# A change to a kernel

A Trainium2 kernel in raw Bass. Each change is traced through the code before it is run; then its result is given, and at the end why.

## The inputs

From the reference program:

~~~python
kernel_name = 'mk_flamingo_gated_d1_seqx_r4_2f8323'
~~~

The reference program's inputs, by name, type and shape:

~~~text
x: float32 [16, 128, 1024]
ctx_4096: float32 [16, 128, 1024]
g_xattn: float32 [1]
g_ffn: float32 [1]
L0_xattn_Wq: float32 [1024, 1024]
L0_xattn_bq: float32 [1024]
L0_xattn_Wk: float32 [1024, 1024]
L0_xattn_bk: float32 [1024]
L0_ffn_A_w: float32 [512, 1024]
L0_ffn_B_w: float32 [1024, 512]
L0_ffn_Wq_w: float32 [16, 1024]
L0_ffn_keys: float32 [64, 16]
~~~

## The kernel

This version passes the check below. Parts that the changes do not touch are left out, as marked.

~~~python
import concourse.bass as bass
from concourse import mybir
from contextlib import ExitStack
class SelfSync:
    def __init__(self, eng, sem):
        self.eng, self.sem, self.n = eng, sem, 0
    def restart(self):
        self.eng.sem_clear(self.sem)
        self.n = 0
    def done(self, ins):
        self.n += 1
        ins.then_inc(self.sem, 1)
        self.eng.wait_ge(self.sem, self.n)
def gated_xattn_moe(nc, x, x_t, ctx, ctx_t, smalls, ident_d, wq_d, wk_d, a_t, b_t, router_w, keys_t, out):
    f32, f32r, i32 = mybir.dt.float32, mybir.dt.float32r, mybir.dt.int32
    ALU, ACT, AX = mybir.AluOpType, mybir.ActivationFunctionType, mybir.AxisListType
    P = 128
    T, D = x.shape
    KD = D // P
    GT = 512
    NG = T // GT
    JB = GT // P
    NT = T // P
    H2 = D // 2
    NB = b_t.shape[0]
    KB = NB // P
    NE = keys_t.shape[1]
    RANK = NB // NE
    RD = keys_t.shape[0]
    ZC = NB // 2 + NE // 2
    SCALE = float(D) ** -0.5
    SCALING = 32 / 16
    EPS = 1e-5
    LOW = -3e38
    MAGIC = float(0x5F3759DF)
    x1_d = nc.dram_tensor("x1_scratch", (T, D), f32, kind="Internal").ap()
    ctx_mgr = ExitStack()
    with ctx_mgr:
        def sem(name):
            return ctx_mgr.enter_context(nc.semaphore(name))
        def persistent(name, shape, dt):
            return ctx_mgr.enter_context(nc.sbuf_tensor(name, shape, dt))
        class Region:
            def __init__(self):
                self.stack = ExitStack()
            def tensor(self, name, shape, dt):
                return self.stack.enter_context(nc.sbuf_tensor(name, shape, dt))
            def again(self):
                self.stack.close()
                self.stack = ExitStack()
        ident = persistent("ident", [P, P], f32)
        ones = persistent("ones", [P, P], f32)
        small = persistent("small", [P, 2 * KD + 2], f32)
        bq_c, bk_c = small[:, 0:KD], small[:, KD:2 * KD]
        tanh_g = persistent("tanh_g", [P, 2], f32)
        neg_mean_w = persistent("neg_mean_w", [P, KD], f32)
        bn = persistent("bn", [P, 12], f32)
        mv = persistent("mv", [P, 2], f32)
        uk = persistent("uk", [P, KD + 1], f32)
        kb_part = persistent("kb_part", [P, 1], f32)
        kb_junk = persistent("kb_junk", [P, KD], f32)
        c_cols = persistent("c_cols", [P, JB], f32)
        rs = persistent("rs", [P, 4, JB], f32)
        rstd = rs[:, 0, 0:1]
        mv2 = persistent("mv2", [P, JB, 2], f32)
        ln2 = persistent("ln2", [P, 2, NT], f32)
        row_max = persistent("row_max", [P, 1], f32)
        neg_max = persistent("neg_max", [P, 2], f32)
        row_sum = persistent("row_sum", [P, 2], f32)
        att_scale = persistent("att_scale", [P, 2], f32)
        top8 = persistent("top8", [P, 16], f32)
        neg_top = persistent("neg_top", [P, 1], f32)
        gate_sum = persistent("gate_sum", [P, 2], f32)
        gate_scale = persistent("gate_scale", [P, 4], f32)
        acc_u = persistent("acc_u", [P, D], f32)
        v_bc = persistent("v_bc", [P, D], f32)
        r_m = Region()
# ... lines 78 to 85 left out
        ct = r_3.tensor("ct", [P, 2, KD, GT], f32r)
        ct_raw = r_3.tensor("ct_raw", [P, KD, GT], f32)
# ... lines 88 to 90 left out
        xnt = r_3.tensor("xnt", [P, 2, KD, P], f32r)
# ... lines 92 to 96 left out
        logits = r_2.tensor("logits", [P, 2, P], f32)
# ... lines 98 to 113 left out
        art = r_m.tensor("art", [P, 2, KD, 2, ZC], f32r)
# ... lines 115 to 117 left out
        ps = ctx_mgr.enter_context(nc.psum_tensor("ps", [P, 8, 512], f32))
# ... lines 119 to 122 left out
        mean_done, wq_hi, wq_lo = sem("mean_done"), sem("wq_hi"), sem("wq_lo")
        wk_hi, wk_lo, wk_used = sem("wk_hi"), sem("wk_lo"), sem("wk_used")
        u_acc, v_acc = sem("u_acc"), sem("v_acc")
        mt_done, mt_hi, mt_lo = sem("mt_done"), sem("mt_hi"), sem("mt_lo")
        uv_ready, uv_done, uk_set, v_set = sem("uv_ready"), sem("uv_done"), sem("uk_set"), sem("v_set")
        ct_in = [sem(f"ct_in{i}") for i in range(2)]
        ct_hi, ct_lo = sem("ct_hi"), [sem(f"ct_lo{i}") for i in range(2)]
        g_done, g_set = sem("g_done"), sem("g_set")
        xt_in = sem("xt_in")
        x_in = [sem(f"x_in{i}") for i in range(JB)]
        c_in = [sem(f"c_in{i}") for i in range(JB)]
        c_done, sc_done, cb_set = sem("c_done"), sem("sc_done"), sem("cb_set")
        max_done, exp_done = sem("max_done"), sem("exp_done")
        at_done, at_hi, at_lo = sem("at_done"), sem("at_hi"), sem("at_lo")
        cn_hi, cn_lo = sem("cn_hi"), sem("cn_lo")
        att_done, x1_done, x1_stats = sem("att_done"), sem("x1_done"), sem("x1_stats")
        x1_st = [sem(f"x1_st{i}") for i in range(JB)]
        a_in = [sem(f"a_in{i}") for i in range(2)]
        b_in = [sem(f"b_in{i}") for i in range(2)]
        r_done, ar_hi, ar_lo, ar_pool, b_hi, b_lo = (
            sem(n) for n in ("r_done", "ar_hi", "ar_lo", "ar_pool", "b_hi", "b_lo"))
        POOL_A = (2, 5, 7)
        DVE_A = tuple(k for k in range(KD) if k not in POOL_A)
        x1_in = [sem(f"x1_in{i}") for i in range(4)]
        ln2_set, xn_set = sem("ln2_set"), sem("xn_set")
# ... lines 148 to 154 left out
        def wait_wk_used(eng, n):
            half, k = divmod(n, KD)
            if k == KD - 1:
                eng.wait_ge(mt_done, 8 * (half + 1))
            else:
                eng.wait_ge(wk_used, n - half + 1)
        def f(ap):
            return ap.bitcast(f32)
        @block.sync
        def _(sp):
            def load_wk(n):
                if n >= 2:
                    sp.wait_ge(wk_lo, n - 1)
                    sp.wait_ge(v_acc, n - 1)
                half, k = divmod(n, KD)
                sp.dma_start(wk_raw[:, n % 2, :], wk_d[k * P:(k + 1) * P, half * H2:(half + 1) * H2])\
                    .then_inc(wk_in[n % 2], 16)
# ... lines 172 to 183 left out
            def load_ct(g, h):
                sp.dma_start(ct_raw[:, h * 4:(h + 1) * 4, :],
                             ctx_t[h * H2:(h + 1) * H2, bass.ds(g * GT, GT)].rearrange("(k p) t -> p k t", p=P))\
                    .then_inc(ct_in[h], 16)
# ... lines 188 to 192 left out
            def load_xt(g):
                sp.dma_start(xt[:], x_t[:, bass.ds(g * GT, GT)].rearrange("(k p) t -> p k t", p=P))\
                    .then_inc(xt_in, 16)
            def load_c(g, j):
                sp.dma_start(c_nat[:, j, :], ctx[bass.ds(g * GT + j * P, P), :]).then_inc(c_in[j], 16)
            def load_x(g, j):
                sp.dma_start(x_nat[:, j, :], x[bass.ds(g * GT + j * P, P), :]).then_inc(x_in[j], 16)
            for j in range(JB):
                load_c(0, j)
            load_xt(0)
            sp.wait_ge(v_acc, 2 * KD)
            sp.dma_start(rw[:], router_w).then_inc(rk_in, 16)
            sp.dma_start(kt[:], keys_t).then_inc(rk_in, 16)
            for h in range(2):
                sp.wait_ge(ct_lo[h], 4)
                load_ct(1, h)
            for j in range(JB):
                load_x(0, j)
            def group(g, more_ct, between=None):
                if more_ct:
                    for h in range(2):
                        sp.wait_ge(ct_lo[h], g * 4 + 8)
                        load_ct(g + 2, h)
                sp.wait_ge(sc_done, g * JB + JB)
                load_xt(g + 1)
                for j in range(JB):
                    sp.wait_ge(cn_lo, g * JB + (j + 1))
                    load_c(g + 1, j)
                    if between and j == JB - 1:
                        between()
                    sp.wait_ge(x1_done, g * JB + (j + 1))
                    sp.dma_start(x1_d[bass.ds(g * GT + j * P, P), :], x_nat[:, j, :]).then_inc(x1_st[j], 16)
                    if j >= 1:
                        sp.wait_ge(x1_st[j - 1], g * 16 + 16)
                        sp.wait_ge(x1_stats, g * JB + j)
                        load_x(g + 1, j - 1)
                sp.wait_ge(x1_st[JB - 1], g * 16 + 16)
                sp.wait_ge(x1_stats, g * JB + JB)
                load_x(g + 1, JB - 1)
            def load_x1(t, slot):
                sp.dma_start(x1[slot][:], x1_d[bass.ds(t * P, P), :]).then_inc(x1_in[slot], 16)
            def load_first_weights():
                sp.wait_ge(g_done, NG * KD)
                for h in range(2):
                    if h == 1:
                        load_x1(0, 0)
                    sp.dma_start(at_raw[:, 4 * h:4 * h + 4, :],
                                 a_t[h * H2:(h + 1) * H2, :].rearrange("(k p) n -> p k n", p=P))\
                        .then_inc(a_in[h], 16)
                load_x1(1, 1)
# ... lines 243 to 251 left out
            def store_out(t, u):
                sp.wait_ge(fin_set, t + 1)
                sp.dma_start(out[bass.ds(t * P, P), :], x1[u][:]).then_inc(out_st[u], 16)
            def next_tile(t, u, n):
                sp.wait_ge(out_st[u], n)
                load_x1(t + 4, u)
            for j in range(JB):
                sp.wait_ge(x1_done, (NG - 1) * JB + j + 1)
                sp.dma_start(x1_d[(NG - 1) * GT + j * P:(NG - 1) * GT + (j + 1) * P, :], x_nat[:, j, :])\
                    .then_inc(x1_st[j], 16)
                store_out(j, j)
                next_tile(j, j, 16)
            for j in range(JB):
                sp.wait_ge(x1_st[j], 16 * NG)
            with sp.Fori(0, 2) as i:
                for w in range(4):
# ... lines 268 to 277 left out
        @block.gpsimd
        def _(pool):
            pool.memset(ones[:], 1.0).then_inc(ones_set, 1)
            def split_ct(g, k):
                pool.wait_ge(ct_hi, g * KD + (k + 1))
                nc.gpsimd.tensor_tensor(ct[:, 1, k, :], ct_raw[:, k, :], f(ct[:, 0, k, :]), ALU.subtract)\
                    .then_inc(ct_lo[1], 1)
            for n in range(2 * KD):
                pool.wait_ge(wk_hi, n + 1)
                nc.gpsimd.tensor_tensor(wk[:, n % 2, 1, :], wk_raw[:, n % 2, :], f(wk[:, n % 2, 0, :]),
                                        ALU.subtract).then_inc(wk_lo, 1)
                if n - (KD + 2) >= 4:
                    split_ct(0, n - (KD + 2))
            for k in (KD - 2, KD - 1):
                split_ct(0, k)
            def split_c(g, j):
                pool.wait_ge(cn_hi, g * JB + (j + 1))
                nc.gpsimd.tensor_tensor(cn[:, 1, :], c_nat[:, j, :], f(cn[:, 0, :]), ALU.subtract)\
                    .then_inc(cn_lo, 1)
            with pool.Fori(0, NG - 1) as g:
                for k in range(KD // 2, KD):
                    split_ct(g + 1, k)
                for j in range(JB):
                    split_c(g, j)
            for k in POOL_A:
                pool.wait_ge(ar_hi, k + 2)
                nc.gpsimd.tensor_tensor(art[:, 1, k, :, 0:NB // 2],
                                        at_raw[:, k, :].rearrange("p (c n) -> p c n", c=2),
                                        f(art[:, 0, k, :, 0:NB // 2]), ALU.subtract).then_inc(ar_pool, 1)
            split_c(NG - 1, 0)
            for k in range(KB):
                pool.wait_ge(b_hi, k + 1)
                nc.gpsimd.tensor_tensor(bt[:, 1, k, :], bt_raw[:, k, :], f(bt[:, 0, k, :]), ALU.subtract)\
                    .then_inc(b_lo, 1)
            for j in range(1, JB):
                split_c(NG - 1, j)
        @block.scalar
        def _(act):
# ... lines 316 to 319 left out
            def split_wk(n):
                act.wait_ge(wk_in[n % 2], 16 * (n // 2 + 1))
                if n >= 2:
                    wait_wk_used(act, n - 2)
                nc.scalar.activation(wk[:, n % 2, 0, :], wk_raw[:, n % 2, :], ACT.Copy).then_inc(wk_hi, 1)
            def evac_mt(p, b):
                act.wait_ge(mt_done, 8 * p + b + 1)
                nc.scalar.activation(mt[:, 0, 4 * p + b % 4, (b // 4) * H2:(b // 4 + 1) * H2], ps[:, b, :],
                                     ACT.Copy).then_inc(mt_hi, 1)
# ... lines 329 to 340 left out
            def split_ct(g, k):
                act.wait_ge(ct_in[k // 4], g * 16 + 16)
                nc.scalar.activation(ct[:, 0, k, :], ct_raw[:, k, :], ACT.Copy).then_inc(ct_hi, 1)
            for n in range(KD + 2, 2 * KD):
                split_wk(n)
# ... lines 346 to 350 left out
            def evac_g(g, i):
                act.wait_ge(g_done, g * KD + (i + 1))
                nc.scalar.activation(gbuf[:, i, :], ps[:, i % 2, :], ACT.Identity, bias=uk[:, i:i + 1])\
                    .then_inc(g_set, 1)
# ... lines 355 to 359 left out
            def exp(g, j):
                act.wait_ge(max_done, g * JB + (j + 1))
                nc.scalar.activation(probs[:, j % 2, :], logits[:, j % 2, :], ACT.Exp,
                                     bias=neg_max[:, j % 2:j % 2 + 1], scale=SCALE,
                                     accum_out=row_sum[:, j % 2:j % 2 + 1]).then_inc(exp_done, 1)
            def split_at(g, j):
                act.wait_ge(at_done, g * JB + (j + 1))
                nc.scalar.activation(at[:, 0, :], ps[:, 7, j * P:(j + 1) * P], ACT.Copy).then_inc(at_hi, 1)
            def split_c(g, j):
                act.wait_ge(c_in[j], g * 16 + 16)
                if j > 0:
                    act.wait_ge(att_done, g * JB + j)
                nc.scalar.activation(cn[:, 0, :], c_nat[:, j, :], ACT.Copy).then_inc(cn_hi, 1)
            def evac_c(g):
                act.wait_ge(sc_done, g * JB + JB)
                nc.scalar.activation(c_bc[:], ps[:, 4, :], ACT.Identity, bias=uk[:, KD:KD + 1]).then_inc(cb_set, 1)
# ... lines 376 to 390 left out
            def split_a(k):
                act.wait_ge(a_in[k // 4], 16)
                nc.scalar.activation(art[:, 0, k, :, 0:NB // 2], at_raw[:, k, :].rearrange("p (c n) -> p c n", c=2),
                                     ACT.Copy).then_inc(ar_hi, 1)
            def split_b(k):
                act.wait_ge(b_in[k // (KB // 2)], 16)
                nc.scalar.activation(bt[:, 0, k, :], bt_raw[:, k, :], ACT.Copy).then_inc(b_hi, 1)
            def normalize(t, u, n):
                act.wait_ge(x1_in[u], n)
                nc.scalar.activation(xn[:], x1[u][:], ACT.Identity, bias=ln2[:, 1, bass.ds(t, 1)],
                                     scale=ln2[:, 0, bass.ds(t, 1)]).then_inc(xn_set, 1)
            def split_xt(s):
                for h in range(2):
                    act.wait_ge(xt_done, s * 2 + (h + 1))
                    nc.scalar.activation(xnt[:, 0, 4 * h:4 * h + 4, :].rearrange("p k t -> p (k t)"),
                                         ps[:, 2 + h, :], ACT.Copy).then_inc(xt_hi, 1)
            def split_zt(s, to=zgt):
                act.wait_ge(zt_done, s + 1)
                nc.scalar.activation(to[:, 0, :, :].rearrange("p k t -> p (k t)"), ps[:, 4, :], ACT.Copy)\
                    .then_inc(zt_hi, 1)
            def exp_top(s):
                act.wait_ge(top_done, s + 1)
                nc.scalar.activation(sc[:, 3, :], sc[:, 0, :], ACT.Exp, bias=neg_top[:]).then_inc(e_done, 1)
# ... lines 414 to 418 left out
            for k in range(KD // 2):
                split_a(k)
            act.wait_ge(ln2_set, NG - 1)
            normalize(0, 0, 16)
            evac_c(last_g)
            for k in range(KD // 2, KD):
                if k == KD // 2 + 1:
                    split_xt(0)
                split_a(k)
            split_c(last_g, 0)
            normalize(1, 1, 16)
            exp(last_g, 0)
            for k in range(KB):
                split_b(k)
            exp_top(0)
            split_xt(1)
            for s in range(1, JB + 1):
                j = s - 1
                split_zt(s - 1)
                split_at(last_g, j)
                if j + 1 < JB:
                    exp(last_g, j + 1)
                normalize(s + 1, (s + 1) % 4, 16 * ((s + 1) // 4 + 1))
                if j + 1 < JB:
                    split_c(last_g, j + 1)
                exp_top(s)
                split_xt(s + 1)
            def tile(s, u, n):
                split_zt(s - 1)
                normalize(s + 1, u, n)
                exp_top(s)
                split_xt(s + 1)
            with act.Fori(0, 2) as i:
                for w in range(4):
                    if w == 2:
                        act.wait_ge(ln2_set, i + 3)
                    tile(i * 4 + (w + 5), (w + 2) % 4, i * 16 + 16 * ((w + 6) // 4 + 1))
            for s in range(NT - 3, NT - 1):
# ... lines 457 to 461 left out
        def _(dve):
            own = SelfSync(dve, dve_self)
            def tt(out_, a, b, op):
                return nc.vector.tensor_tensor(out_, a, b, op)
            def row_stats(src, to=mv[:]):
                nc.vector.bn_stats(bn[:, 0:6], src[:, 0:H2])
                own.done(nc.vector.bn_stats(bn[:, 6:12], src[:, H2:D]))
                return nc.vector.bn_aggr(to, bn[:])
            def rstd_of(var, w):
                y, v, h, a = (rs[:, c, 0:w] for c in range(4))
                nc.vector.tensor_scalar(h, var, -0.5, -0.5 * EPS, ALU.mult, ALU.add)
                own.done(nc.vector.tensor_scalar(v, var, EPS, None, ALU.add))
                own.done(nc.vector.tensor_scalar(a.bitcast(i32), v.bitcast(i32), 1, None, ALU.logical_shift_right))
                own.done(nc.vector.tensor_scalar(y.bitcast(i32), a.bitcast(i32), -1.0, MAGIC, ALU.mult, ALU.add))
                for step in range(3):
                    if w == 1:
                        own.done(nc.vector.scalar_tensor_tensor(a, y, h, y, ALU.mult, ALU.mult))
                    else:
                        own.done(tt(a, y, y, ALU.mult))
                        own.done(tt(a, a, h, ALU.mult))
                    own.done(nc.vector.scalar_tensor_tensor(y, a, 1.5, y, ALU.add, ALU.mult))
            def add_to_v(n):
                half, k = divmod(n, KD)
                dve.wait_ge(wk_in[n % 2], 16 * (n // 2 + 1))
                if n > 0:
                    dve.wait_ge(v_acc, n)
                vh = v_bc[:, half * H2:(half + 1) * H2]
                raw = wk_raw[:, n % 2, :]
                if k == 0:
                    nc.vector.tensor_scalar(vh, raw, bq_c[:, 0:1], None, ALU.mult).then_inc(v_acc, 1)
                else:
                    nc.vector.scalar_tensor_tensor(vh, raw, bq_c[:, k:k + 1], vh, ALU.mult, ALU.add)\
                        .then_inc(v_acc, 1)
            def evac_mt(p, b):
                dve.wait_ge(mt_hi, 8 * p + b + 1)
                cols = slice((b // 4) * H2, (b // 4 + 1) * H2)
                tt(mt[:, 1, 4 * p + b % 4, cols], ps[:, b, :], f(mt[:, 0, 4 * p + b % 4, cols]), ALU.subtract)\
                    .then_inc(mt_lo, 1)
            for k in range(KD):
# ... lines 501 to 510 left out
                for h in range(2):
                    dve.wait_ge(wq_hi, 2 * k + h + 1)
                    cols = slice(h * H2, (h + 1) * H2)
                    nc.vector.scalar_tensor_tensor(wq[:, 1, k, cols], raw[:, cols], neg_mean_w[:, k:k + 1],
                                                   f(wq[:, 0, k, cols]), ALU.add, ALU.subtract).then_inc(wq_lo, 1)
                if k == 0:
                    nc.vector.tensor_scalar(acc_u[:], raw, bk_c[:, 0:1], None, ALU.mult).then_inc(u_acc, 1)
                else:
                    nc.vector.scalar_tensor_tensor(acc_u[:], raw, bk_c[:, k:k + 1], acc_u[:],
                                                   ALU.mult, ALU.add).then_inc(u_acc, 1)
                dve.wait_ge(u_acc, k + 1)
            own.done(nc.vector.tensor_tensor(kb_junk[:], bq_c, bk_c, ALU.mult))
            own.done(nc.vector.tensor_reduce(kb_part[:], kb_junk[:], AX.X, ALU.add))
            own.done(row_stats(acc_u))
            own.done(nc.vector.tensor_scalar(acc_u[:], acc_u[:], mv[:, 0:1], None, ALU.subtract))
            add_to_v(KD)
            for b in range(8):
                evac_mt(0, b)
                if b == 3:
                    add_to_v(KD + 1)
            def split_ct(g, k):
                dve.wait_ge(ct_hi, g * KD + (k + 1))
                tt(ct[:, 1, k, :], ct_raw[:, k, :], f(ct[:, 0, k, :]), ALU.subtract).then_inc(ct_lo[0], 1)
            for n in range(KD + 2, 2 * KD):
                add_to_v(n)
                if n - (KD + 2) < KD // 2:
                    split_ct(0, n - (KD + 2))
            dve.wait_ge(v_acc, 2 * KD)
            nc.vector.tensor_copy(kb_junk[:, 0:1], kb_part[:]).then_inc(uv_ready, 1)
            for b in range(8):
                evac_mt(1, b)
            dve.wait_ge(uv_done, 1)
            own.done(nc.vector.tensor_copy(v_bc[:].rearrange("p (h n) -> p h n", h=2), ps[:, 5:7, :]))
            def c_column(g, j):
                dve.wait_ge(c_in[j], g * 16 + 16)
                if not (isinstance(g, int) and g == 0 and j == 0):
                    dve.wait_ge(c_done, g * JB + j)
                nc.vector.scalar_tensor_tensor(acc_u[:], c_nat[:, j, :], 1.0, v_bc[:], ALU.mult, ALU.mult,
                                               accum_out=c_cols[:, j:j + 1]).then_inc(c_done, 1)
            for j in range(JB):
                c_column(0, j)
            def softmax_head(g, j):
                dve.wait_ge(x_in[j], g * 16 + 16)
                own.done(row_stats(x_nat[:, j, :]))
                rstd_of(mv[:, 1:2], 1)
                if j == 0:
                    dve.wait_ge(cb_set, g + 1)
                if j >= 2:
                    dve.wait_ge(exp_done, g * JB + (j - 1))
                own.done(nc.vector.scalar_tensor_tensor(
                    logits[:, j % 2, :], ps[:, 7, j * P:(j + 1) * P], rstd,
                    c_bc[:, j * P:(j + 1) * P], ALU.mult, ALU.add))
                own.done(nc.vector.tensor_reduce(row_max[:], logits[:, j % 2, :], AX.X, ALU.max))
                nc.vector.tensor_scalar(neg_max[:, j % 2:j % 2 + 1], row_max[:], -SCALE, None, ALU.mult)\
                    .then_inc(max_done, 1)
            def split_at(g, j):
                dve.wait_ge(at_hi, g * JB + (j + 1))
                tt(at[:, 1, :], ps[:, 7, j * P:(j + 1) * P], f(at[:, 0, :]), ALU.subtract).then_inc(at_lo, 1)
                own.done(nc.vector.reciprocal(att_scale[:, 0:1], row_sum[:, j % 2:j % 2 + 1]))
                own.done(tt(att_scale[:, 1:2], att_scale[:, 0:1], tanh_g[:, 0:1], ALU.mult))
            def add_attended(g, j, bank):
                dve.wait_ge(att_done, g * JB + (j + 1))
                xj = x_nat[:, j, :].rearrange("p (h n) -> p h n", h=2)
                nc.vector.scalar_tensor_tensor(xj, ps[:, bank:bank + 2, :], att_scale[:, 1:2], xj,
                                               ALU.mult, ALU.add).then_inc(x1_done, 1)
                dve.wait_ge(x1_done, g * JB + (j + 1))
                row_stats(x_nat[:, j, :], mv2[:, j, :]).then_inc(x1_stats, 1)
                dve.wait_ge(x1_stats, g * JB + (j + 1))
            def group_norms(g):
                rstd_of(mv2[:, :, 1], JB)
                nc.vector.tensor_copy(ln2[:, 0, bass.ds(g * JB, JB)], rs[:, 0, :])
                nc.vector.scalar_tensor_tensor(ln2[:, 1, bass.ds(g * JB, JB)], mv2[:, :, 0], -1.0, rs[:, 0, :],
                                               ALU.mult, ALU.mult).then_inc(ln2_set, 1)
                dve.wait_ge(ln2_set, g + 1)
            dve.wait_ge(tanh_done, 1)
            with dve.Fori(0, NG - 1) as g:
                own.restart()
                for k in range(KD // 2):
                    split_ct(g + 1, k)
                softmax_head(g, 0)
                for j in range(JB):
                    split_at(g, j)
                    if j + 1 < JB:
                        softmax_head(g, j + 1)
                    if j >= 1:
                        c_column(g + 1, j - 1)
                    if j == JB - 1:
                        c_column(g + 1, j)
                    add_attended(g, j, 5)
                group_norms(g)
            own.restart()
            def split_a(k):
                dve.wait_ge(ar_hi, k + 2)
                tt(art[:, 1, k, :, 0:NB // 2], at_raw[:, k, :].rearrange("p (c n) -> p c n", c=2),
                   f(art[:, 0, k, :, 0:NB // 2]), ALU.subtract).then_inc(ar_lo, 1)
            def split_xt(s):
                for h in range(2):
                    dve.wait_ge(xt_hi, s * 2 + (h + 1))
                    tt(xnt[:, 1, 4 * h:4 * h + 4, :].rearrange("p k t -> p (k t)"), ps[:, 2 + h, :],
                       f(xnt[:, 0, 4 * h:4 * h + 4, :]).rearrange("p k t -> p (k t)"), ALU.subtract)\
                        .then_inc(xt_lo, 1)
            def split_zt(s, to=zgt):
                dve.wait_ge(zt_hi, s + 1)
                tt(to[:, 1, :, :].rearrange("p k t -> p (k t)"), ps[:, 4, :],
                   f(to[:, 0, :, :]).rearrange("p k t -> p (k t)"), ALU.subtract).then_inc(zt_lo, 1)
            def gates(s, u):
                dve.wait_ge(z_done, s + 1)
                own.done(nc.vector.tensor_copy(sc[:, 0, :].rearrange("p (c e) -> p c e", c=2),
                                               ps[:, 0:2, NB // 2:ZC]))
                own.done(nc.vector.max(top8[:, 0:8], sc[:, 0, :]))
                nc.vector.tensor_scalar(neg_top[:], top8[:, 0:1], -1.0, None, ALU.mult).then_inc(top_done, 1)
                own.done(nc.vector.match_replace(sc[:, 1, :], top8[:, 0:8], sc[:, 0, :], LOW))
                own.done(nc.vector.max(top8[:, 8:16], sc[:, 1, :]))
                own.done(nc.vector.match_replace(sc[:, 2, :], top8[:, 8:16], sc[:, 1, :], LOW))
                dve.wait_ge(e_done, s + 1)
                own.done(nc.vector.scalar_tensor_tensor(gate[:], sc[:, 2, :], LOW, sc[:, 3, :], ALU.is_equal,
                                                        ALU.mult, accum_out=gate_sum[:, 0:1]))
                nc.vector.tensor_tensor(
                    zg[:].rearrange("p (c e r) -> p c e r", c=2, r=RANK),
                    ps[:, 0:2, 0:NB // 2].rearrange("p c (e r) -> p c e r", r=RANK),
                    gate[:].rearrange("p (c e) -> p c e", c=2).unsqueeze(3).to_broadcast([P, 2, NE // 2, RANK]),
                    ALU.mult).then_inc(zg_set, 1)
                own.done(nc.vector.reciprocal(gate_sum[:, 1:2], gate_sum[:, 0:1]))
                own.done(nc.vector.scalar_tensor_tensor(gate_scale[:, u:u + 1], gate_sum[:, 1:2], SCALING,
                                                        tanh_g[:, 1:2], ALU.mult, ALU.mult))
            def finish(s, u):
                dve.wait_ge(o_done, s + 1)
                xu = x1[u][:].rearrange("p (h n) -> p h n", h=2)
                nc.vector.scalar_tensor_tensor(xu, ps[:, 5:7, :], gate_scale[:, u:u + 1], xu, ALU.mult, ALU.add)\
                    .then_inc(fin_set, 1)
            last_g = NG - 1
            dve.wait_ge(ar_hi, 1)
            tt(art[:, 1, :, :, NB // 2:ZC], ps[:, 1, :].rearrange("p (k c e) -> p k c e", k=KD, c=2),
               f(art[:, 0, :, :, NB // 2:ZC]), ALU.subtract).then_inc(ar_lo, 1)
            for k in DVE_A:
                if k == DVE_A[4]:
                    split_xt(0)
                split_a(k)
            softmax_head(last_g, 0)
            gates(0, 0)
            split_xt(1)
            for s in range(1, JB + 1):
                j = s - 1
                split_zt(s - 1)
                split_at(last_g, j)
                if j + 1 < JB:
                    softmax_head(last_g, j + 1)
                add_attended(last_g, j, 2)
                gates(s, s % 4)
                split_xt(s + 1)
                finish(s - 1, (s - 1) % 4)
            group_norms(last_g)
            def tile(s, u):
                split_zt(s - 1)
                gates(s, u)
                split_xt(s + 1)
                finish(s - 1, (u - 1) % 4)
            with dve.Fori(0, 2) as i:
# ... lines 669 to 678 left out
            for h in range(2):
                dve.wait_ge(last_o, h + 1)
                cols = slice(h * H2, (h + 1) * H2)
                nc.vector.scalar_tensor_tensor(x1[3][:, cols], ps[:, 5 + h, :], gate_scale[:, 3:4], x1[3][:, cols],
                                               ALU.mult, ALU.add).then_inc(last_fin, 1)
        @block.tensor
        def _(pe):
            HILO = ((0, 0), (0, 1), (1, 0))
            pe.wait_ge(ones_set, 1)
            for _ in range(10):
                nc.tensor.matmul(ps[:, 7, 0:P], ones[:], ones[:], start=True, stop=True)
            for p in range(2):
                for k in range(KD):
                    n = p * KD + k
                    pe.wait_ge(wk_lo, n + 1)
                    for b in range(8):
# ... lines 695 to 703 left out
                        if k == KD - 1:
                            last.then_inc(mt_done, 1)
                    if k < KD - 1:
                        last.then_inc(wk_used, 1)
            def g_chunk(g, i):
                if not isinstance(g, int) or g > 0:
                    pe.wait_ge(g_set, g * KD + (i - 1))
                elif i >= 2:
                    pe.wait_ge(g_set, i - 1)
                else:
                    pe.wait_ge(mt_lo, 8 + i + 1)
                for k in range(KD):
                    if i == 0:
                        pe.wait_ge(ct_lo[k // 4], g * 4 + (k % 4 + 1))
                        if isinstance(g, int) and g == 0 and k >= 4:
                            pe.wait_ge(mt_lo, 8 + (k - 4) + 1)
                    for q, (a, c) in enumerate(HILO):
                        last = nc.tensor.matmul(ps[:, i % 2, :], mt[:, a, k, i * P:(i + 1) * P], ct[:, c, k, :],
                                                start=(k == 0 and q == 0), stop=(k == KD - 1 and q == 2))
                last.then_inc(g_done, 1)
            g_chunk(0, 0)
            pe.wait_ge(uv_ready, 1)
# ... lines 726 to 730 left out
            for h in range(2):
                last = nc.tensor.matmul(ps[:, 5 + h, :], ones[:], v_bc[:, h * H2:(h + 1) * H2], start=True, stop=True)
            last.then_inc(uv_done, 1)
            for i in range(1, KD):
                g_chunk(0, i)
            pe.wait_ge(ident_in, 16)
            def scores(g):
                pe.wait_ge(xt_in, g * 16 + 16)
                pe.wait_ge(g_set, g * KD + KD)
                for j in range(JB):
                    cols = slice(j * P, (j + 1) * P)
                    for k in range(KD):
                        nc.tensor.matmul(ps[:, 7, cols], xt[:, k, cols], gbuf[:, k, cols],
                                         start=(k == 0), stop=(k == KD - 1))
                    pe.wait_ge(c_done, g * JB + (j + 1))
                    nc.tensor.matmul(ps[:, 4, cols], c_cols[:, j:j + 1].to_broadcast([P, P]), ident[:],
                                     start=True, stop=True).then_inc(sc_done, 1)
            def transpose_probs(g, j):
                pe.wait_ge(exp_done, g * JB + (j + 1))
                nc.tensor.transpose(ps[:, 7, j * P:(j + 1) * P], probs[:, j % 2, :], ident[:]).then_inc(at_done, 1)
            def attend(g, j, bank):
                pe.wait_ge(at_lo, g * JB + (j + 1))
                pe.wait_ge(cn_lo, g * JB + (j + 1))
                for h in range(2):
                    for q, (a, c) in enumerate(HILO):
                        last = nc.tensor.matmul(ps[:, bank + h, :], at[:, a, :], cn[:, c, h * H2:(h + 1) * H2],
                                                start=(q == 0), stop=(q == 2))
                last.then_inc(att_done, 1)
            with pe.Fori(0, NG - 1) as g:
                scores(g)
# ... lines 761 to 771 left out
            for k in range(KD):
                last = nc.tensor.matmul(ps[:, 1, k * NE:(k + 1) * NE], rw[:, k * P:(k + 1) * P], kt[:],
                                        start=True, stop=True)
            last.then_inc(r_done, 1)
            scores(NG - 1)
            def transpose_x(s):
                pe.wait_ge(xn_set, s + 1)
                for h in range(2):
                    for k in range(4):
                        c = 4 * h + k
                        last = nc.tensor.transpose(ps[:, 2 + h, k * P:(k + 1) * P], xn[:, c * P:(c + 1) * P], ident[:])
                    last.then_inc(xt_done, 1)
            def experts_in(s, ks=range(KD), first=False):
                for k in ks:
                    if k % 4 == 0:
                        pe.wait_ge(xt_lo, s * 2 + (k // 4 + 1))
                    if first:
                        if k in POOL_A:
                            pe.wait_ge(ar_pool, POOL_A.index(k) + 1)
                        else:
                            pe.wait_ge(ar_lo, DVE_A.index(k) + 2)
                    for q, (a, c) in enumerate(HILO):
                        for h in range(2):
                            last = nc.tensor.matmul(ps[:, h, 0:ZC], xnt[:, a, k, :], art[:, c, k, h, :],
                                                    start=(k == 0 and q == 0), stop=(k == KD - 1 and q == 2))
                if ks[-1] == KD - 1:
                    last.then_inc(z_done, 1)
            def transpose_z(s):
                pe.wait_ge(zg_set, s + 1)
                for k in range(KB):
                    last = nc.tensor.transpose(ps[:, 4, k * P:(k + 1) * P], zg[:, k * P:(k + 1) * P], ident[:])
                last.then_inc(zt_done, 1)
            def experts_out(s, ks=range(KB), first=False):
                if ks[0] == 0:
                    pe.wait_ge(zt_lo, s + 1)
                    if first:
                        pe.wait_ge(b_lo, KB)
                    else:
                        pe.wait_ge(fin_set, s)
                for k in ks:
                    for q, (a, c) in enumerate(HILO):
                        for h in range(2):
                            last = nc.tensor.matmul(ps[:, 5 + h, :], zgt[:, a, k, :], bt[:, c, k, h * H2:(h + 1) * H2],
                                                    start=(k == 0 and q == 0), stop=(k == KB - 1 and q == 2))
                if ks[-1] == KB - 1:
                    last.then_inc(o_done, 1)
            last_g = NG - 1
            transpose_x(0)
            experts_in(0, first=True)
            transpose_x(1)
            transpose_probs(last_g, 0)
            transpose_z(0)
            for s in range(1, JB + 1):
                j = s - 1
                experts_in(s, range(KD // 2))
                pe.wait_ge(xt_lo, s * 2 + 2)
                attend(last_g, j, 2)
                experts_in(s, range(KD // 2, KD))
                pe.wait_ge(x1_done, last_g * JB + j + 1)
                transpose_x(s + 1)
                experts_out(s - 1, first=(s == 1))
                if j + 1 < JB:
                    transpose_probs(last_g, j + 1)
                transpose_z(s)
            with pe.Fori(JB + 1, NT - 1) as s:
                experts_in(s)
                transpose_x(s + 1)
                experts_out(s - 1)
# ... lines 840 to 846 left out
            for h in range(2):
                for k in range(KB):
                    for q, (a, c) in enumerate(HILO):
                        last = nc.tensor.matmul(ps[:, 5 + h, :], zgt_last[:, a, k, :],
                                                bt[:, c, k, h * H2:(h + 1) * H2], start=(k == 0 and q == 0), stop=(k == KB - 1 and q == 2))
                last.then_inc(last_o, 1)
def kernel(x, ctx_4096, g_xattn, g_ffn, L0_xattn_Wq, L0_xattn_bq, L0_xattn_Wk, L0_xattn_bk,
           L0_ffn_A_w, L0_ffn_B_w, L0_ffn_Wq_w, L0_ffn_keys):
# ... lines 855 to 857 left out
    B, S, D = x.shape
    x2, c2 = np.reshape(x, (B * S, D)), np.reshape(ctx_4096, (B * S, D))
    def columns(v):
        return np.reshape(v, (-1, 128)).T
# ... lines 862 to 871 left out
    args = [nc.dram_tensor(f"in_{k}", v.shape, mybir.dt.from_np(v.dtype), kind="ExternalInput").ap()
            for k, v in arrays.items()]
    out = nc.dram_tensor("out_x", (B * S, D), mybir.dt.float32, kind="ExternalOutput").ap()
# ... lines 875 to 878 left out
~~~

## The check

Each version is built for the chip and then run in the instruction-level simulator with its race detector on. The run must end, and the outputs must be finite and agree with the reference within bounds. A version can fail by a data race, a semaphore race, a deadlock, NaN or inf, wrong values, a read of memory that it has not written, or a refusal by the build. The simulator fills memory that was never written with NaN and refuses most reads of bytes that still belong to an earlier tile.

## Change 1, to the kernel above

~~~diff
--- before.py
+++ after.py
@@ -61,7 +61,7 @@
         kb_junk = persistent("kb_junk", [P, KD], f32)
         c_cols = persistent("c_cols", [P, JB], f32)
         rs = persistent("rs", [P, 4, JB], f32)
-        rstd = rs[:, 0, 0:1]
+        r1 = persistent("r1", [P, JB], f32)
         mv2 = persistent("mv2", [P, JB, 2], f32)
         ln2 = persistent("ln2", [P, 2, NT], f32)
         row_max = persistent("row_max", [P, 1], f32)
@@ -126,7 +126,8 @@
         mt_done, mt_hi, mt_lo = sem("mt_done"), sem("mt_hi"), sem("mt_lo")
         uv_ready, uv_done, uk_set, v_set = sem("uv_ready"), sem("uv_done"), sem("uk_set"), sem("v_set")
         ct_in = [sem(f"ct_in{i}") for i in range(2)]
-        ct_hi, ct_lo = sem("ct_hi"), [sem(f"ct_lo{i}") for i in range(2)]
+        ct_hi, ct_lo, ct_pool = sem("ct_hi"), sem("ct_lo"), sem("ct_pool")
+        CD, CP = 3, KD - 3
         g_done, g_set = sem("g_done"), sem("g_set")
         xt_in = sem("xt_in")
         x_in = [sem(f"x_in{i}") for i in range(JB)]
@@ -204,28 +205,32 @@
             sp.dma_start(rw[:], router_w).then_inc(rk_in, 16)
             sp.dma_start(kt[:], keys_t).then_inc(rk_in, 16)
             for h in range(2):
-                sp.wait_ge(ct_lo[h], 4)
+                if h == 0:
+                    sp.wait_ge(ct_lo, CD)
+                sp.wait_ge(ct_pool, (KD // 2 - CD, CP)[h])
                 load_ct(1, h)
             for j in range(JB):
                 load_x(0, j)
             def group(g, more_ct, between=None):
                 if more_ct:
                     for h in range(2):
-                        sp.wait_ge(ct_lo[h], g * 4 + 8)
+                        if h == 0:
+                            sp.wait_ge(ct_lo, g * CD + 2 * CD)
+                        sp.wait_ge(ct_pool, g * CP + (CP + (KD // 2 - CD, CP)[h]))
                         load_ct(g + 2, h)
                 sp.wait_ge(sc_done, g * JB + JB)
                 load_xt(g + 1)
                 for j in range(JB):
                     sp.wait_ge(cn_lo, g * JB + (j + 1))
                     load_c(g + 1, j)
+                    if j >= 1:
+                        sp.wait_ge(x1_st[j - 1], g * 16 + 16)
+                        sp.wait_ge(x1_stats, g * JB + j)
+                        load_x(g + 1, j - 1)
                     if between and j == JB - 1:
                         between()
                     sp.wait_ge(x1_done, g * JB + (j + 1))
                     sp.dma_start(x1_d[bass.ds(g * GT + j * P, P), :], x_nat[:, j, :]).then_inc(x1_st[j], 16)
-                    if j >= 1:
-                        sp.wait_ge(x1_st[j - 1], g * 16 + 16)
-                        sp.wait_ge(x1_stats, g * JB + j)
-                        load_x(g + 1, j - 1)
                 sp.wait_ge(x1_st[JB - 1], g * 16 + 16)
                 sp.wait_ge(x1_stats, g * JB + JB)
                 load_x(g + 1, JB - 1)
@@ -281,12 +286,12 @@
             def split_ct(g, k):
                 pool.wait_ge(ct_hi, g * KD + (k + 1))
                 nc.gpsimd.tensor_tensor(ct[:, 1, k, :], ct_raw[:, k, :], f(ct[:, 0, k, :]), ALU.subtract)\
-                    .then_inc(ct_lo[1], 1)
+                    .then_inc(ct_pool, 1)
             for n in range(2 * KD):
                 pool.wait_ge(wk_hi, n + 1)
                 nc.gpsimd.tensor_tensor(wk[:, n % 2, 1, :], wk_raw[:, n % 2, :], f(wk[:, n % 2, 0, :]),
                                         ALU.subtract).then_inc(wk_lo, 1)
-                if n - (KD + 2) >= 4:
+                if n - (KD + 2) >= CD:
                     split_ct(0, n - (KD + 2))
             for k in (KD - 2, KD - 1):
                 split_ct(0, k)
@@ -295,7 +300,7 @@
                 nc.gpsimd.tensor_tensor(cn[:, 1, :], c_nat[:, j, :], f(cn[:, 0, :]), ALU.subtract)\
                     .then_inc(cn_lo, 1)
             with pool.Fori(0, NG - 1) as g:
-                for k in range(KD // 2, KD):
+                for k in range(CD, KD):
                     split_ct(g + 1, k)
                 for j in range(JB):
                     split_c(g, j)
@@ -430,12 +435,13 @@
             exp(last_g, 0)
             for k in range(KB):
                 split_b(k)
-            exp_top(0)
             split_xt(1)
             for s in range(1, JB + 1):
                 j = s - 1
+                split_at(last_g, j)
+                if s == 1:
+                    exp_top(0)
                 split_zt(s - 1)
-                split_at(last_g, j)
                 if j + 1 < JB:
                     exp(last_g, j + 1)
                 normalize(s + 1, (s + 1) % 4, 16 * ((s + 1) // 4 + 1))
@@ -530,10 +536,10 @@
                     add_to_v(KD + 1)
             def split_ct(g, k):
                 dve.wait_ge(ct_hi, g * KD + (k + 1))
-                tt(ct[:, 1, k, :], ct_raw[:, k, :], f(ct[:, 0, k, :]), ALU.subtract).then_inc(ct_lo[0], 1)
+                tt(ct[:, 1, k, :], ct_raw[:, k, :], f(ct[:, 0, k, :]), ALU.subtract).then_inc(ct_lo, 1)
             for n in range(KD + 2, 2 * KD):
                 add_to_v(n)
-                if n - (KD + 2) < KD // 2:
+                if n - (KD + 2) < CD:
                     split_ct(0, n - (KD + 2))
             dve.wait_ge(v_acc, 2 * KD)
             nc.vector.tensor_copy(kb_junk[:, 0:1], kb_part[:]).then_inc(uv_ready, 1)
@@ -549,16 +555,18 @@
                                                accum_out=c_cols[:, j:j + 1]).then_inc(c_done, 1)
             for j in range(JB):
                 c_column(0, j)
-            def softmax_head(g, j):
+            def norm1(g, j):
                 dve.wait_ge(x_in[j], g * 16 + 16)
                 own.done(row_stats(x_nat[:, j, :]))
                 rstd_of(mv[:, 1:2], 1)
+                own.done(nc.vector.tensor_copy(r1[:, j:j + 1], rs[:, 0, 0:1]))
+            def softmax_head(g, j):
                 if j == 0:
                     dve.wait_ge(cb_set, g + 1)
                 if j >= 2:
                     dve.wait_ge(exp_done, g * JB + (j - 1))
                 own.done(nc.vector.scalar_tensor_tensor(
-                    logits[:, j % 2, :], ps[:, 7, j * P:(j + 1) * P], rstd,
+                    logits[:, j % 2, :], ps[:, 7, j * P:(j + 1) * P], r1[:, j:j + 1],
                     c_bc[:, j * P:(j + 1) * P], ALU.mult, ALU.add))
                 own.done(nc.vector.tensor_reduce(row_max[:], logits[:, j % 2, :], AX.X, ALU.max))
                 nc.vector.tensor_scalar(neg_max[:, j % 2:j % 2 + 1], row_max[:], -SCALE, None, ALU.mult)\
@@ -576,28 +584,38 @@
                 dve.wait_ge(x1_done, g * JB + (j + 1))
                 row_stats(x_nat[:, j, :], mv2[:, j, :]).then_inc(x1_stats, 1)
                 dve.wait_ge(x1_stats, g * JB + (j + 1))
-            def group_norms(g):
-                rstd_of(mv2[:, :, 1], JB)
-                nc.vector.tensor_copy(ln2[:, 0, bass.ds(g * JB, JB)], rs[:, 0, :])
-                nc.vector.scalar_tensor_tensor(ln2[:, 1, bass.ds(g * JB, JB)], mv2[:, :, 0], -1.0, rs[:, 0, :],
-                                               ALU.mult, ALU.mult).then_inc(ln2_set, 1)
-                dve.wait_ge(ln2_set, g + 1)
+            def norm2(g, j, n):
+                rstd_of(mv2[:, j:j + n, 1], n)
+                own.done(nc.vector.tensor_copy(ln2[:, 0, bass.ds(g * JB + j, n)], rs[:, 0, 0:n]))
+                last = nc.vector.scalar_tensor_tensor(ln2[:, 1, bass.ds(g * JB + j, n)], mv2[:, j:j + n, 0], -1.0,
+                                                      rs[:, 0, 0:n], ALU.mult, ALU.mult)
+                if j + n == JB:
+                    last.then_inc(ln2_set, 1)
+                    dve.wait_ge(ln2_set, g + 1)
+                else:
+                    own.done(last)
             dve.wait_ge(tanh_done, 1)
+            for j in range(JB - 1):
+                norm1(0, j)
             with dve.Fori(0, NG - 1) as g:
                 own.restart()
-                for k in range(KD // 2):
+                for k in range(CD):
                     split_ct(g + 1, k)
                 softmax_head(g, 0)
                 for j in range(JB):
                     split_at(g, j)
+                    if j == 0:
+                        norm1(g, JB - 1)
                     if j + 1 < JB:
                         softmax_head(g, j + 1)
                     if j >= 1:
                         c_column(g + 1, j - 1)
+                        norm1(g + 1, j - 1)
                     if j == JB - 1:
                         c_column(g + 1, j)
+                        norm2(g, 0, JB - 1)
                     add_attended(g, j, 5)
-                group_norms(g)
+                norm2(g, JB - 1, 1)
             own.restart()
             def split_a(k):
                 dve.wait_ge(ar_hi, k + 2)
@@ -613,10 +631,10 @@
                 dve.wait_ge(zt_hi, s + 1)
                 tt(to[:, 1, :, :].rearrange("p k t -> p (k t)"), ps[:, 4, :],
                    f(to[:, 0, :, :]).rearrange("p k t -> p (k t)"), ALU.subtract).then_inc(zt_lo, 1)
-            def gates(s, u):
+            def gates(s, u, bank=0):
                 dve.wait_ge(z_done, s + 1)
                 own.done(nc.vector.tensor_copy(sc[:, 0, :].rearrange("p (c e) -> p c e", c=2),
-                                               ps[:, 0:2, NB // 2:ZC]))
+                                               ps[:, bank:bank + 2, NB // 2:ZC]))
                 own.done(nc.vector.max(top8[:, 0:8], sc[:, 0, :]))
                 nc.vector.tensor_scalar(neg_top[:], top8[:, 0:1], -1.0, None, ALU.mult).then_inc(top_done, 1)
                 own.done(nc.vector.match_replace(sc[:, 1, :], top8[:, 0:8], sc[:, 0, :], LOW))
@@ -627,7 +645,7 @@
                                                         ALU.mult, accum_out=gate_sum[:, 0:1]))
                 nc.vector.tensor_tensor(
                     zg[:].rearrange("p (c e r) -> p c e r", c=2, r=RANK),
-                    ps[:, 0:2, 0:NB // 2].rearrange("p c (e r) -> p c e r", r=RANK),
+                    ps[:, bank:bank + 2, 0:NB // 2].rearrange("p c (e r) -> p c e r", r=RANK),
                     gate[:].rearrange("p (c e) -> p c e", c=2).unsqueeze(3).to_broadcast([P, 2, NE // 2, RANK]),
                     ALU.mult).then_inc(zg_set, 1)
                 own.done(nc.vector.reciprocal(gate_sum[:, 1:2], gate_sum[:, 0:1]))
@@ -647,19 +665,20 @@
                     split_xt(0)
                 split_a(k)
             softmax_head(last_g, 0)
-            gates(0, 0)
+            norm1(last_g, JB - 1)
             split_xt(1)
+            gates(0, 0, 5)
             for s in range(1, JB + 1):
                 j = s - 1
+                split_at(last_g, j)
                 split_zt(s - 1)
-                split_at(last_g, j)
                 if j + 1 < JB:
                     softmax_head(last_g, j + 1)
                 add_attended(last_g, j, 2)
                 gates(s, s % 4)
                 split_xt(s + 1)
                 finish(s - 1, (s - 1) % 4)
-            group_norms(last_g)
+            norm2(last_g, 0, JB)
             def tile(s, u):
                 split_zt(s - 1)
                 gates(s, u)
@@ -685,7 +704,7 @@
         def _(pe):
             HILO = ((0, 0), (0, 1), (1, 0))
             pe.wait_ge(ones_set, 1)
-            for _ in range(10):
+            for _ in range(18):
                 nc.tensor.matmul(ps[:, 7, 0:P], ones[:], ones[:], start=True, stop=True)
             for p in range(2):
                 for k in range(KD):
@@ -714,7 +733,10 @@
                     pe.wait_ge(mt_lo, 8 + i + 1)
                 for k in range(KD):
                     if i == 0:
-                        pe.wait_ge(ct_lo[k // 4], g * 4 + (k % 4 + 1))
+                        if k < CD:
+                            pe.wait_ge(ct_lo, g * CD + (k + 1))
+                        else:
+                            pe.wait_ge(ct_pool, g * CP + (k - CD + 1))
                         if isinstance(g, int) and g == 0 and k >= 4:
                             pe.wait_ge(mt_lo, 8 + (k - 4) + 1)
                     for q, (a, c) in enumerate(HILO):
@@ -781,7 +803,7 @@
                         c = 4 * h + k
                         last = nc.tensor.transpose(ps[:, 2 + h, k * P:(k + 1) * P], xn[:, c * P:(c + 1) * P], ident[:])
                     last.then_inc(xt_done, 1)
-            def experts_in(s, ks=range(KD), first=False):
+            def experts_in(s, ks=range(KD), first=False, bank=0):
                 for k in ks:
                     if k % 4 == 0:
                         pe.wait_ge(xt_lo, s * 2 + (k // 4 + 1))
@@ -792,7 +814,7 @@
                             pe.wait_ge(ar_lo, DVE_A.index(k) + 2)
                     for q, (a, c) in enumerate(HILO):
                         for h in range(2):
-                            last = nc.tensor.matmul(ps[:, h, 0:ZC], xnt[:, a, k, :], art[:, c, k, h, :],
+                            last = nc.tensor.matmul(ps[:, bank + h, 0:ZC], xnt[:, a, k, :], art[:, c, k, h, :],
                                                     start=(k == 0 and q == 0), stop=(k == KD - 1 and q == 2))
                 if ks[-1] == KD - 1:
                     last.then_inc(z_done, 1)
@@ -817,13 +839,14 @@
                     last.then_inc(o_done, 1)
             last_g = NG - 1
             transpose_x(0)
-            experts_in(0, first=True)
+            experts_in(0, first=True, bank=5)
             transpose_x(1)
             transpose_probs(last_g, 0)
-            transpose_z(0)
             for s in range(1, JB + 1):
                 j = s - 1
                 experts_in(s, range(KD // 2))
+                if s == 1:
+                    transpose_z(0)
                 pe.wait_ge(xt_lo, s * 2 + 2)
                 attend(last_g, j, 2)
                 experts_in(s, range(KD // 2, KD))
~~~

### Trace

1. Hunks in order.
 - `rstd` alias becomes `r1` [P, JB], a new persistent SBUF buffer.
 - `ct_lo[0..1]` becomes `ct_lo` (DVE, k 0..2) and `ct_pool` (Pool, k 3..7); CD=3, CP=5.
 - SP: new ct waits; `load_x(g+1, j-1)` moves ahead of `between` and of the store of j.
 - Pool: split ranges start at CD.
 - ACT tail: `split_at` before `exp_top(0)` and `split_zt`; `exp_top(0)` after `split_xt(1)`.
 - DVE: `norm1` separated from `softmax_head`; `group_norms` becomes `norm2`; `gates` takes a bank; tail reordered.
 - PE: 18 warm-up matmuls on bank 7; `g_chunk` waits; `experts_in(0)` in banks 5,6; `transpose_z(0)` moves into s=1.

2. Are the ct counts consistent? KD=8 follows from `(k // 4)` and halves of 4. Pool prologue: `n - (KD + 2) >= CD` gives k=3,4,5 at n=13,14,15, then k=6,7: five increments. DVE gives k=0,1,2: three. Each loop trip adds 5 and 3. PE in group g waits `ct_lo >= g*3 + (k+1)` for k<3, and `ct_pool >= g*5 + (k-2)` for the rest; at g=1, k=3 that is 6, Pool's first split of trip 0. The numbers match. ct_raw half 0 is k 0..3: at first load SP waits ct_lo 3 and ct_pool 1; half 1 waits ct_pool 5. In `group(g)` the waits are 3g+6, 5g+6, 5g+10, which is the end of group g+1's splits for that half. Each lo split follows its hi split through ct_hi, so ACT's read of ct_raw is covered too.

3. Does Pool's earlier `split_ct(0, 3)` at n=13 stall the weights? Pool has already issued wk_lo 14. `load_wk(15)` needs wk_lo 14 and v_acc 14, and ACT's `split_wk(14)` needs wk_used for n=12. None needs Pool past n=13. ACT's `split_ct` calls in that stretch are left out. DVE's own `split_ct(0, 0)` at n=10, unchanged, needs ct_hi to advance between weight steps, so the two are interleaved. No cycle appears.

4. Who writes r1 before it is read? `norm1(0, 0..2)` runs before the loop; `norm1(g, 3)` runs at j=0 before `softmax_head(g, 3)` at j=2. At j=1,2,3, `norm1(g+1, j-1)` fills columns 0,1,2 for the next trip, after `softmax_head(g, 0..2)` read them and waited through `own.done`. Trip NG-2 fills columns 0..2 for last_g; `norm1(last_g, JB - 1)` fills column 3. The copy ends in `own.done`, so the same-engine hazard the Trainium skill's VectorE page describes (no DRAIN protection for a following read) is met by a semaphore. The [P,1] slice of r1 is a legal pointer scalar.

5. Can `norm1(g+1, j-1)` block for ever? It needs x_in[j-1] at 16(g+1)+16. SP at j waits cn_lo 4g+j+1, loads c, waits x1_st[j-1] and x1_stats 4g+j, then loads. The store of j-1 was issued at SP's previous step; x1_stats 4g+j came from `add_attended(g, j-1)`, one DVE trip earlier. The cn_lo value needs ACT `split_c(g, j)`, whose printed waits are c_in[j] and att_done 4g+j, also already produced when `add_attended(g, j-1)` ran. ACT's loop body is left out; however, at j=3 the old `c_column(g+1, 3)` already needed `split_c(g, 3)` at this same place. At j=3 the load now precedes `between()`, so the g_done wait cannot hold it up, and `between` needs only PE chunks. `norm1(g, 3)` uses a load issued at the end of `group(g-1)`, after x1_stats 4g. Before the loop, `load_x(0, j)` follows `load_ct(1, 1)`, whose ct_pool 5 does not involve those DVE instructions. The chain ends each time.

6. Is x_nat overwritten too early? `load_x(g+1, j-1)` still waits for the store's full 16 and for x1_stats. The full increment means landed, per the Trainium skill's DMA page. `norm1(g+1, j-1)` waits x_in, and the later `add_attended(g+1, j-1)` writes after it on DVE.

7. norm2: `norm2(g, 0, 3)` sits before `add_attended(g, 3)`, reading mv2 columns 0..2, each waited for through x1_stats. Width 3 uses the tt path; `norm2(g, 3, 1)` gives [P,1] operands, legal as the scalar `h`. The first part ends in `own.done`; the second increments ln2_set once per group and waits. Thus ln2_set NG-1 covers all four columns. In the last group `norm2(last_g, 0, 4)` increments once. `own.restart()` at each trip comes after the last self increment has been waited for, including those of the pre-loop `norm1` calls. No clear overtakes an increment.

8. Tail, banks 5 and 6. Could `experts_in(0, bank=5)` overwrite attended data unread? PE waits xt_lo 1, made by DVE `split_xt(0)` after the loop, hence after x1_done for (NG-2, 3). The next writer, `experts_out(0)`, waits zt_lo 1, made by `split_zt(0)` after `gates(0, 0, 5)` raised zg_set. During gates(0), PE may touch banks 0,1 (`experts_in(1)`), then bank 4 after zg_set; never 5 or 6. `start` in bank 5 clears only that bank.

9. Banks 0 and 1: `experts_in(1)` starts before gates(0). Old bank 1 readers were router evacuations, done before ar_lo 1, which `experts_in(0)` k=0 waited past (ar_lo 2). Bank 0's evac_g ended before `scores(NG-1)` by g_set. `experts_in(2)` follows `transpose_z(1)`, which waits zg_set 2, so gates(1) has read banks 0,1. At s=1 the end-of-loop `transpose_z(s)` still runs with s=1, so z tiles 0 and 1 appear once each.

10. Cycle in the tail? PE: transpose_x(1), transpose_probs(0), half of experts_in(1), transpose_z(0), attend(0). DVE: softmax_head(0), norm1, split_xt(1), gates(0), split_at(0), split_zt(0). ACT: exp(0), split_b, split_xt(1), split_at(0), exp_top(0), split_zt(0).
 - transpose_probs(0) needs exp_done from ACT's exp(0), which needs max_done from softmax_head(0): available.
 - xt_lo 3 comes from `split_xt(1)`, before gates: available.
 - gates(0) needs z_done 1 and e_done 1; ACT reaches exp_top(0) after split_at(0), whose at_done comes from transpose_probs(0).
 - transpose_z(0) then gets zg_set, ACT and DVE split_zt(0) follow; attend(0) gets at_lo.
Later trips: PE issues transpose_probs(j+1) before transpose_z(s), which suits `split_at` before `split_zt`.

11. Bank 7 and bank 4 conflicts: while ACT `split_at(0)` reads bank 7, DVE can be in norm1, split_xt (2,3) or gates (5,6). DVE reads bank 7 only after at_hi; `softmax_head(1)` follows that. Bank 4's earlier reader `evac_c(last_g)` precedes exp_top(0) on ACT and its cb_set was waited for by softmax_head(0), so transpose_z(0) comes after. For banks 2,3, attend(0) waits xt_lo 4.
For xnt, xt_done of s=1 follows experts_in(0) in PE order, and matmuls complete in program order.

12. Space and warm-up: r1 adds 16 bytes per partition; the total cannot be formed. The eight extra matmuls read `ones` after ones_set and write bank 7, which the weight matmuls of b = 7 then overwrite with start.

13. Weighing: no fault survives. The riskiest new access is `experts_in(0)` in banks 5,6 followed by `experts_out(0)`; it is closed by `pe.wait_ge(zt_lo, s + 1)`. The residual risk is in the left-out ACT and PE loop bodies, where `norm1(g+1, j-1)` could meet an unseen order. The forecast is a pass.

Verdict before the run: it passes the check (chance of passing: 85 in 100).

### Result

The version passed the check.

## Why change 1 passed

A near version deadlocked:

~~~text
DeadlockException: Deadlock detected!
simulate(): machine quiescent with 20 timeline(s) still parked — deadlock:
  core 0 I-1507: parked on SemWait { wait: SyncWait { sync_type: semaphore, id: 134, ant_name: Some("x_in0"), wait_mode: sem_ge_reg, wait_value: None, wait_reg: Some("DVE_tmp_1499") }, receive_overhead_ns: 7 }
  core 0 I-3207: parked on SemWait { wait: SyncWait { sync_type: semaphore, id: 153, ant_name: Some("x1_done"), wait_mode: sem_ge_reg, wait_value: None, wait_reg: Some("PE_tmp_2962") }, receive_overhead_ns: 12 }
[cut]
~~~

From that version to this one:

~~~diff
--- before.py
+++ after.py
@@ -224,12 +224,12 @@
                     sp.wait_ge(cn_lo, g * JB + (j + 1))
                     load_c(g + 1, j)
+                    if j >= 1:
+                        sp.wait_ge(x1_st[j - 1], g * 16 + 16)
+                        sp.wait_ge(x1_stats, g * JB + j)
+                        load_x(g + 1, j - 1)
                     if between and j == JB - 1:
                         between()
                     sp.wait_ge(x1_done, g * JB + (j + 1))
                     sp.dma_start(x1_d[bass.ds(g * GT + j * P, P), :], x_nat[:, j, :]).then_inc(x1_st[j], 16)
-                    if j >= 1:
-                        sp.wait_ge(x1_st[j - 1], g * 16 + 16)
-                        sp.wait_ge(x1_stats, g * JB + j)
-                        load_x(g + 1, j - 1)
                 sp.wait_ge(x1_st[JB - 1], g * 16 + 16)
                 sp.wait_ge(x1_stats, g * JB + JB)
~~~

The easiest place to break is the new read of the next group's x inside the current DVE trip. At j = 1, 2, 3, DVE runs `norm1(g + 1, j - 1)`, which waits on `x_in[j - 1]`, before `add_attended(g, j, 5)`. That load must not depend on `add_attended(g, j, 5)`.

Here SP issues `load_x(g + 1, j - 1)` before `sp.wait_ge(x1_done, g * JB + (j + 1))`. Its own waits, `x1_st[j - 1]` and `x1_stats` at 4g + j, come from the previous `add_attended` and store. So the load can finish first.

In the near version the load came after that x1_done wait. At j = 1, SP needs x1_done 4g + 2, which only `add_attended(g, 1, 5)` gives, while DVE is still in `norm1(g + 1, 0)`. The message agrees: a wait on `x_in0` with a `DVE_tmp` register is parked. A `PE_tmp` wait on `x1_done` is parked too, likely a consequence; its line is left out. The SP entry is not shown, but `norm1(g + 1, 0)` is the only wait on `x_in0` with a register in the printed DVE code, and the diff moves only this load.

In the original kernel the late load was safe: x_in was awaited only in the next trip's `softmax_head`. The rule, from the code: a load that DVE awaits must not stand behind a store needing DVE's later work.

On a chip. No chip run of this version is shown, and a pass in the simulator leaves that open.

The trace in hindsight. The forecast was right. Step 5 decided it: it takes x1_stats 4g + j from `add_attended(g, j-1)` and lets the load follow directly on those waits, so ahead of the `x1_done` wait for j, which removes the very cycle the near version fell into. Step 13 ranked banks 5 and 6 as the riskiest access, although the near run shows the x load order to be the fragile place. No step's conclusion is found false; step 5's "one DVE trip earlier" should read one j step earlier in the same trip.

Step 3 leans on ACT's left-out `split_ct` calls and step 5 on ACT's left-out loop body; the pass settles both for the simulator. Step 12 leaves the space total open; the build settles it.

To carry over. When a consumer's wait on a load is moved earlier in a loop trip, check that no wait ahead of that load on the issuing queue needs work the consumer does only afterwards.
